# A change to a kernel

A Trainium2 kernel in raw Bass. Each change is traced through the code before it is run; then its result is given, and at the end why.

## The inputs

From the reference program:

~~~python
kernel_name = 'mk_flamingo_gated_d4_seqx_r8_c74a87'
~~~

The reference program's inputs, by name, type and shape:

~~~text
x: float32 [16, 128, 256]
ctx_2048: float32 [16, 128, 256]
mask_BxS2_bk0: bool [16, 128]
g_xattn: float32 [4]
g_ffn: float32 [4]
L0_xattn_decay: float32 []
L0_xattn_W_in: float32 [256, 256]
L0_xattn_b_in: float32 [256]
L0_xattn_W_out: float32 [256, 256]
L0_xattn_b_out: float32 [256]
L0_xattn_gamma: float32 [256]
L0_xattn_beta: float32 [256]
L0_ffn_weight: float32 [256, 256]
L0_ffn_scale_weight: float32 [256]
L0_ffn_bias: float32 [256]
L1_ffn_router_w: float32 [16, 256]
L1_ffn_w_gate: float32 [16, 256, 176]
L1_ffn_w_up: float32 [16, 256, 176]
L1_ffn_w_down: float32 [16, 176, 256]
L1_ffn_sh_gate: float32 [256, 704]
L1_ffn_sh_up: float32 [256, 704]
L1_ffn_sh_down: float32 [704, 256]
L1_ffn_sh_gate_w: float32 [256, 1]
L2_xattn_Wq: float32 [256, 256]
L2_xattn_Wk: float32 [256, 256]
L2_xattn_Wv: float32 [256, 256]
L2_ffn_wa: float32 [256, 16]
L2_ffn_rg: float32 [16, 256, 128]
L2_ffn_rgb: float32 [16, 128]
L2_ffn_rw1: float32 [16, 256, 128]
L2_ffn_rb1: float32 [16, 128]
L2_ffn_rw2: float32 [16, 128, 256]
L2_ffn_rb2: float32 [16, 256]
L2_ffn_sg: float32 [2, 256, 128]
L2_ffn_sgb: float32 [2, 128]
L2_ffn_sw1: float32 [2, 256, 128]
L2_ffn_sb1: float32 [2, 128]
L2_ffn_sw2: float32 [2, 128, 256]
L2_ffn_sb2: float32 [2, 256]
L3_xattn_gamma: float32 []
L3_ffn_gate_weight: float32 [16, 256]
L3_ffn_expert_bias: float32 [16]
L3_ffn_gate_proj: float32 [16, 128, 256]
L3_ffn_up_proj: float32 [16, 128, 256]
L3_ffn_down_proj: float32 [16, 256, 128]
L3_ffn_shared_gate: float32 [128, 256]
L3_ffn_shared_up: float32 [128, 256]
L3_ffn_shared_down: float32 [256, 128]
~~~

## The kernel

This version passes the check below. Parts that the changes do not touch are left out, as marked.

~~~python
import itertools
from contextlib import ExitStack
import concourse.bass as bass
from concourse import mybir
F32 = mybir.dt.float32
BF16 = mybir.dt.bfloat16
I32 = mybir.dt.int32
U8 = mybir.dt.uint8
ALU = mybir.AluOpType
ACT = mybir.ActivationFunctionType
AX = mybir.AxisListType
ds = bass.ds
P = 128
NB = 16
D = 256
C = D // P
NE = 16
W = D + 8
# ... lines 19 to 25 left out
ROUTED = -(-((4 * NB * P + NE * (P - 1)) // P) // 8) * 8
# ... lines 27 to 31 left out
class Chain:
    def __init__(self, eng, sem, base=0):
        self.eng, self.sem, self.base, self.n = eng, sem, base, 0
    def __call__(self, ins):
        ins.then_inc(self.sem, 1)
        self.n += 1
        self.eng.wait_ge(self.sem, self.base + self.n)
        return ins
def flat(ap):
    return ap.rearrange("p a b -> p (a b)")
# ... lines 42 to 83 left out
def _build(nc, io, top):
# ... lines 85 to 87 left out
    bank = [top.enter_context(nc.psum_tensor(f"bank{i}", [P, 512], F32)) for i in range(8)]
# ... lines 89 to 104 left out
    rows = sb("rows", [P, 2, 4, D])
# ... lines 106 to 110 left out
    small, at = {"mask": sb("mask", [P, NB, P], U8), "l2_b2": sb("l2_b2", [P, D])}, 0
# ... lines 112 to 124 left out
    turns_past = sb("turns_past", [P, 2, 4], I32)
# ... lines 126 to 132 left out
    slots_in, slots_out, bias_rows = io["slots_in"], io["slots_out"], io["bias_rows"]
# ... lines 134 to 138 left out
    ctxT_loaded, pack_loaded, late_loaded, rest_loaded = (
        top.enter_context(nc.semaphore(n)) for n in ("ctxT_loaded", "pack_loaded", "late_loaded", "rest_loaded"))
    moe_loaded = [top.enter_context(nc.semaphore(f"moe_loaded{i}")) for i in range(3)]
    out_stored = top.enter_context(nc.semaphore("out_stored"))
# ... lines 143 to 148 stand in the diff
    zero_runs = (30, 24, 12)
    def write_zeros(eng, stage):
        of_lane = slots_in.rearrange("(p r) d -> p (r d)", p=P).rearrange("p (k n) -> p k n", n=PIECE)
        nothing = gbias[:].bitcast(F32)[:, 0:PIECE].unsqueeze(1)
# ... lines 153 to 168 left out
    KV_SETUP, KV_LINEAR, KV_ATTENTION, KV_HEADS = range(0, 8), range(8, 10), range(10, 12), range(12, NB)
# ... lines 170 to 173 left out
    def kv_place(home):
        return (row_space[:, 4 * D:6 * D], row_space[:, 6 * D:8 * D], flat(small["l0_win"]), flat(small["l0_wout"]),
                flat(small["l0_w"]))[home]
    def kv_product(out, n):
        for c in range(C):
            last = nc.tensor.matmul(out[:].rearrange("p (s d) -> p s d", s=2), ctxT[:, n, c, :], w_kv[:, :, c, :],
                                    start=(c == 0), stop=(c == C - 1))
        last.then_inc(kv_done, 1)
    def kv_store(act, out, n):
        home = kv_home[n]
        act.wait_ge(kv_done, n + 1)
        if kv_uses(home, n):
            act.wait_ge(kv_stored[home], kv_uses(home, n))
        nc.scalar.copy(kv_place(home), out[:]).then_inc(kv_copied, 1)
        act.wait_ge(kv_copied, n + 1)
        act.dma_start(io["kv"][:, n, :], kv_place(home)).then_inc(kv_stored[home], 16)
# ... lines 190 to 194 left out
    def carver(layer=None):
        names = [k for k, _ in PACKED]
        begin, end = (sum(n for _, n in PACKED[:names.index(k)]) for k in ("l0_gamma", "l1_router"))
        space, at, limit = (pack, [begin], end) if layer == 1 else (weights, [18 * (C * 2 * 128 + D)], WEIGHTS)
# ... lines 199 to 216 left out
    def setup_and_decay(measure, root, stats_ready, rooted, zeroed):
        with ExitStack() as st:
            sem = lambda n: nc.alloc_semaphore(f"l0a_{n}")
            x_in = [sem(f"x_in{i}") for i in range(4)]
            ctx_in = [sem(f"ctx_in{i}") for i in range(4)]
            (cleared, gates_ready, own, cw_ready, based, beta_added, sums_done, sumT_ready, in_done, inT_ready,
             s_done, s_copied, spread, summed, g_ready, x_ready, w_ready) = (
                sem(n) for n in ("cleared", "gates", "own", "cw", "based", "beta", "sums", "sumT", "in", "inT",
# ... lines 225 to 252 left out
            def _(act):
# ... lines 254 to 267 left out
                nc.scalar.copy(summary, bank[1][0:NB, D:2 * D]).then_inc(s_copied, 1)
# ... lines 269 to 271 left out
            def _(pool):
# ... lines 273 to 275 left out
                pool.iota(numbers_i[:], pattern=[[1, ROUTED]], base=0, channel_multiplier=0).then_inc(cleared, 1)
                pool.iota(lanes_i[:], pattern=[[0, 4]], base=1, channel_multiplier=1).then_inc(cleared, 1)
                pool.iota(base_i[:], pattern=[[NB * P, NE]], base=1, channel_multiplier=0).then_inc(cleared, 1)
# ... lines 279 to 283 left out
                nc.gpsimd.affine_select(out=ident[:], in_=ident[:], compare_op=ALU.not_equal, fill=1.0, base=0,
                                        pattern=[[-1, P]], channel_multiplier=1).then_inc(cleared, 1)
# ... lines 286 to 418 left out
    def linear(measure, root, stats_ready, rooted, kept, blocked):
        with ExitStack() as st:
            sem = lambda n: nc.alloc_semaphore(f"l0f_{n}")
# ... lines 422 to 424 left out
            XT, Y = bank[0:2], bank[2:6]
# ... lines 426 to 444 left out
            def _(pe):
                def turn(b):
# ... lines 447 to 466 left out
            def _(act):
# ... lines 468 to 472 left out
                for b in range(NB):
# ... lines 474 to 476 left out
                    nc.scalar.copy(flat(xT[:, b % 2]), XT[b % 2][:, 0:D]).then_inc(xT_ready, 1)
# ... lines 478 to 499 left out
    def masked_attention(measure, root, stats_ready, rooted, kept, blocked):
        carve = carver(1)
        with ExitStack() as st:
            sem = lambda n: nc.alloc_semaphore(f"l1a_{n}")
            (normed, turned, xT_ready, s_ready, m_ready, shift_ready, exp_ready, e_turned, eT_ready, y_ready, own,
             factor_ready, added) = (sem(n) for n in ("normed", "turned", "xT", "s", "m", "shift", "exp", "et", "eT",
# ... lines 506 to 510 left out
            total = carve([P, 2])
            factor = carve([P, 4])
            bias_part = [carve([P, NE]).bitcast(BF16) for _ in range(3)]
            b_parted, b_own, b_out = (sem(n) for n in ("b_part", "b_own", "b_out"))
            block = st.enter_context(nc.Block())
            XT, S, ET, Y = bank[0:2], bank[2:4], bank[4:6], bank[6:8]
# ... lines 517 to 542 left out
            def _(pe):
                pe.wait_ge(ctxT_loaded, 16)
                def turn(b):
# ... lines 546 to 583 left out
            def _(act):
# ... lines 585 to 587 left out
                def copy_x(b):
# ... lines 589 to 591 left out
                    nc.scalar.copy(flat(xT[:, b % 2]), XT[b % 2][:, 0:D]).then_inc(xT_ready, 1)
                def exps(b):
# ... lines 594 to 597 left out
                    nc.scalar.activation(e[:, b % 2, :], score[:, b % 2, :], ACT.Exp, scale=-1.0,
                                         bias=shift[:, b % 2:b % 2 + 1],
                                         accum_out=total[:, b % 2:b % 2 + 1]).then_inc(exp_ready, 1)
# ... lines 601 to 610 left out
            def _(dve):
# ... lines 612 to 626 left out
                def invert(b):
                    nc.vector.reciprocal(factor[:, b % 4:b % 4 + 1], total[:, b % 2:b % 2 + 1]).then_inc(own, 1)
# ... lines 629 to 658 left out
    def many_heads(tiles, scattered):
        H, HD, G, W, N = 32, 8, 4, 32, 8
        ROOT_SCALE = 8192.0
        carve = carver()
        with ExitStack() as st:
            sem = lambda n: nc.alloc_semaphore(f"l2a_{n}")
            (normed, turned, xT_ready, p_ready, squared, sum_ready, root_ready, scaled, qk_turned, q_spread, k_ready,
             lg_ready, v_ready, s_ready, e_ready, pv_done, pvT_ready, turned_back, i_ready, o_ready, added, own,
             pool_own, tri_ready, sel_ready, cnt_copied, placed, route_own, mask_ready, row_added, var_ready, rstd_ready, mean_ready, l_ready, r_normed, cleared, counted) = (
                sem(n) for n in ("normed", "turned", "xT", "p", "sq", "sum", "root", "scaled", "qkt", "q", "k", "lg",
# ... lines 669 to 675 stand in the diff
            sq = flat(small["l0_win"])
            qk = small["l0_wout"]
            pvT = flat(small["l0_w"])
            mean = [carve([P, 2 * H]) for _ in range(2)]
# ... lines 680 to 683 left out
            rowmask = carve([P, 4])
            v = [carve([P, C, G * 4, W]) for _ in range(2)]
            e = carve([P, C * G, 4, P])
            inv = carve([P, H])
            o = carve([P, H, HD])
# ... lines 689 to 705 left out
            block = st.enter_context(nc.Block(no_gpsimd_drain=True))
            S, PV, PROJ, T = bank[0:4], bank[4], bank[5:7], bank[7]
            place = lambda c: slice(2 * HD * c, 2 * HD * c + HD)
            iterations = range(-6, NB + 3)
            def there(b):
                return 0 <= b < NB
            @block.sync
            def _(sp):
# ... lines 714 to 720 stand in the diff
                                         ).then_inc(kv_in[n % 4], 16)
                gu, dn, _, _, shared_dn = moe_views(2)
                gu, each = flat(gu.rearrange("p e c i -> p e (c i)")), C * 2 * MOE[2]["I"]
                sp.dma_start(gu[:, NB * each:], io["l2_gu"][:, NB * each:]).then_inc(moe_loaded[1], 16)
# ... lines 725 to 732 left out
            def _(pool):
                nc.gpsimd.memset(rowmask[:], 1.0).then_inc(mask_ready, 1)
                for i in range(2):
                    nc.gpsimd.memset(v[i][:], 0.0).then_inc(mask_ready, 1)
                pool.wait_ge(mask_ready, 3)
# ... lines 738 to 755 stand in the diff
                        pool.wait_ge(placed, 2)
                    pool.indirect_dma_start(out=slots_in, in_=xn_wide[:, t, :], in_offset=None,
                                            out_offset=bass.IndirectOffsetOnAxis(ap=row_in[:, t, i:i + 1], axis=0)
                                            ).then_inc(scattered, 16)
                sent = itertools.product(range(MIDDLE), range(2))
                def rstds(b):
                    pool.wait_ge(var_ready, b + 5)
                    nc.gpsimd.tensor_tensor(rr[:, b % 2, :], vv[:, b % 2, :], neg_half[:, 0:2],
                                            ALU.pow).then_inc(rstd_ready, 1)
                def roots(b):
# ... lines 766 to 769 left out
                    step(nc.gpsimd.tensor_scalar(y[:].bitcast(I32), m[:].bitcast(I32), -0.5, float(0x5f3759df),
                                                 ALU.mult, ALU.add))
                    for i, three in enumerate((3.0, 12.0, 768.0)):
# ... lines 773 to 778 left out
                    last.then_inc(root_ready, 1)
                    pool.wait_ge(root_ready, b + 1)
                for b in iterations:
                    if -4 <= b <= NB + 1:
# ... lines 783 to 788 stand in the diff
            def _(pe):
                def small_results_taken(b):
                    if there(b - 3):
                        pe.wait_ge(l_ready, b - 2)
# ... lines 793 to 801 left out
                def scores(b, c):
# ... lines 803 to 805 left out
                    for g in range(G):
                        rows = slice(32 * g, 32 * g + 32)
                        if N * b + G * c + g >= 4:
                            pe.wait_ge(e_ready, N * b + G * (c - 1) + g + 1)
                        nc.tensor.matmul(S[g][:], kT[b % 2][rows, c, :],
                                         qm[b % 2][rows, c].rearrange("p j q -> p (j q)"), start=True, stop=True,
                                         tile_position=(32 * g, 0)).then_inc(s_ready, 1)
                def values(b, c):
                    pe.wait_ge(e_ready, N * b + G * (c + 1))
# ... lines 815 to 859 left out
                def count(b):
                    if b == count_in:
                        pe.wait_ge(l_ready, b - 2)
                        chosen = rt["sel"][:, 0:MIDDLE]
                        pe.wait_ge(tri_ready, 2)
                        pe.wait_ge(sel_ready, 1)
                        nc.tensor.matmul(T[:, D + NE:D + NE + n_counts], rt["before"], flat(chosen), start=True,
# ... lines 867 to 874 left out
                                                stop=(c == C - 1))
                    last.then_inc(lg_ready, 1)
                def project(b):
                    pe.wait_ge(xT_ready, b + 1)
# ... lines 879 to 887 stand in the diff
                        values(b - 1, 1)
                    if there(b + 1):
                        turn_qk(b + 1)
                    if there(b - 1):
# ... lines 892 to 895 left out
                        turn_x(b)
                    if there(b):
                        values(b, 0)
                    if there(b - 3):
# ... lines 900 to 905 stand in the diff
                def exps(b, c, g):
                    act.wait_ge(s_ready, N * b + G * c + g + 1)
                    if g == 0 and b:
                        act.wait_ge(pv_done, C * (b - 1) + c + 1)
                    nc.scalar.activation(e[:, G * c + g].rearrange("p j q -> p (j q)"), S[g][:], ACT.Exp,
                                         scale=HD ** -0.5 / ROOT_SCALE ** 2).then_inc(e_ready, 1)
                def copy_sums(b):
# ... lines 913 to 915 left out
                    nc.scalar.copy(pvT[:], PV[:]).then_inc(pvT_ready, 1)
                def copy_x(b):
# ... lines 918 to 922 left out
                    half = slice(0 if there(b + 3) else 1, 2 if there(b - 3) else 1)
                    nc.scalar.copy(xxT[:, half].rearrange("p i q -> p (i q)"),
                                   T[:, half.start * D:half.stop * D]).then_inc(xT_ready, 1)
                def copy_v(b):
                    if there(b + 1):
                        if b >= 1:
                            act.wait_ge(pv_done, C * b)
                        for c in range(C):
                            nc.scalar.copy(v[(b + 1) % 2][:, c, :, place(c)],
                                           kv[:, b + 1, 1, c * P:(c + 1) * P].rearrange("p (h d) -> p h d", d=HD)
# ... lines 933 to 935 left out
                        nc.scalar.activation(second_logits[:, b - 3, :], T[:, D:D + NE], ACT.Exp, scale=-1.0
                                             ).then_inc(l_ready, 1)
                def square(b):
                    if b:
# ... lines 940 to 953 stand in the diff
                            exps(b, *divmod(n, G))
                        if n == 1 and there(b - 1):
                            copy_sums(b - 1)
                        if n == 5 and (there(b + 3) or there(b - 3)):
                            copy_x(b)
                        if n == 7 and (there(b + 1) or there(b - 3)):
# ... lines 960 to 972 stand in the diff
                    else:
                        dve.wait_ge(row_added, 4 * b + i)
                    nc.vector.scalar_tensor_tensor(x[:, b, :], rows[:, b % 2, i, :], weight[:, b, i:i + 1],
                                                   x[:, b, :], ALU.mult, ALU.add).then_inc(row_added, 1)
                means = itertools.count(1)
# ... lines 978 to 994 left out
                def squares_sum(b):
# ... lines 996 to 998 left out
                    nc.vector.tensor_reduce(mean[b % 2][:], sq.rearrange("p (h d) -> p h d", d=HD), AX.X,
                                            ALU.add).then_inc(own, 1)
                def mean_of_squares(b):
                    m = mean[b % 2]
                    dve.wait_ge(own, b + 1)
                    nc.vector.tensor_scalar(m[:], m[:], 1.0 / HD, 1e-6, ALU.mult, ALU.add).then_inc(sum_ready, 1)
                def scale(b, i):
# ... lines 1006 to 1009 left out
                    raw = (PROJ[b % 2][:, 0:D], kv[:, b, 0, :])[i]
                    nc.vector.tensor_tensor(qk[:, i].rearrange("p (h d) -> p h d", h=H),
                                            raw.rearrange("p (h d) -> p h d", d=HD),
                                            rn[b % 2][:, i * H:(i + 1) * H].unsqueeze(2).broadcast_to([P, H, HD]),
# ... lines 1014 to 1019 stand in the diff
                                            T[:, 0:D].rearrange("p (c q) -> p c q", c=C).unsqueeze(2)
                                            .broadcast_to([P, C, 4, P]),
                                            rowmask[:].unsqueeze(1).unsqueeze(3).broadcast_to([P, C, 4, P]),
                                            ALU.mult).then_inc(q_spread, 1)
                    nc.vector.tensor_copy(flat(kT[b % 2]), T[:, D:2 * D]).then_inc(k_ready, 1)
                each = PV[:].rearrange("p (h w) -> p h w", w=2 * HD)
                def invert(b):
                    dve.wait_ge(turned_back, b + 1)
                    nc.vector.reciprocal(inv[:], each[:, :, HD]).then_inc(i_ready, 1)
                def divide(b):
                    dve.wait_ge(i_ready, b + 1)
                    nc.vector.tensor_tensor(o[:].rearrange("p (c k) d -> p k c d", c=C),
                                            each[:, :, 0:HD].rearrange("p (k c) d -> p k c d", c=C),
                                            inv[:].rearrange("p (k c) -> p k c", c=C).unsqueeze(3)
                                            .broadcast_to([P, 4 * G, C, HD]), ALU.mult).then_inc(o_ready, 1)
                def finish(b):
                    dve.wait_ge(o_ready, b + 1)
                    nc.vector.scalar_tensor_tensor(x[:, b, :], flat(o), tg_x[:, 2:3], x[:, b, :], ALU.mult,
# ... lines 1038 to 1055 left out
                def norms(b):
                    if -4 <= b <= NB + 1:
                        dve.wait_ge(rstd_ready, b + 5)
# ... lines 1059 to 1108 left out
    def channel_heads(rt, scattered):
        H, HD, L = 8, 16, D
        G, N, AHEAD, SB, TB = 4, 8, 14, 3, 3
        carve = carver()
        with ExitStack() as st:
            sem = lambda n: nc.alloc_semaphore(f"l3a_{n}")
            (factors, normed, k_ready, v_ready, s_ready, m_ready, m_turned, xm_ready, st_ready, e_ready, pv_done,
# ... lines 1116 to 1118 left out
             late_rooted) = (
                sem(n) for n in ("f", "normed", "k", "v", "s", "m", "mt", "xm", "st", "e", "pv", "pvc", "ot", "i", "o",
# ... lines 1121 to 1125 left out
            rows_in = [sem(f"rows{i}") for i in range(len(loads))]
            half = carve([P, 2])
# ... lines 1128 to 1152 left out
            block = st.enter_context(nc.Block(no_gpsimd_drain=True))
            S, ST, PV, T = bank[0:SB], bank[SB:SB + TB], bank[6], bank[7]
# ... lines 1155 to 1186 left out
            def _(sp):
                of_token = slots_out[0:NB * P * 4].rearrange("(t p i) d -> p t i d", p=P, i=4)
                for i, (t0, t1) in enumerate(loads):
                    sp.dma_start(pairs_of[:, t0:t1], of_token[:, t0:t1, 0:2, :]).then_inc(rows_in[i], 16)
# ... lines 1191 to 1193 left out
            def _(pool):
# ... lines 1195 to 1217 left out
                nc.gpsimd.memset(half[:], 1.0).then_inc(mask_ready, 1)
                nc.gpsimd.memset(minus[:], 0.0).then_inc(mask_ready, 1)
                for i in range(2):
                    nc.gpsimd.memset(v[i][:], 1.0).then_inc(mask_ready, 1)
                pool.wait_ge(mask_ready, 4)
                for g in range(G):
                    rows = slice(32 * g, 32 * g + 32)
                    nc.gpsimd.affine_select(out=half[rows], in_=half[rows], compare_op=ALU.is_ge, fill=0.0, base=0,
                                            pattern=[[-HD, 2]], channel_multiplier=1).then_inc(mask_ready, 1)
                    nc.gpsimd.affine_select(out=minus[rows], in_=minus[rows], compare_op=ALU.not_equal, fill=-1.0,
                                            base=-HD, pattern=[[HD, 2]], channel_multiplier=1).then_inc(mask_ready, 1)
                pool.wait_ge(mask_ready, 4 + 2 * G)
                for g in range(G):
                    rows = slice(32 * g, 32 * g + 32)
                    nc.gpsimd.affine_select(out=half[rows], in_=half[rows], compare_op=ALU.is_ge, fill=0.0,
                                            base=HD - 1, pattern=[[HD, 2]], channel_multiplier=-1
# ... lines 1234 to 1241 left out
                for i in range(2):
                    sign = 1 - 2 * i
                    nc.gpsimd.affine_select(out=rt["order"][:, i], in_=rt["order"][:, i], compare_op=ALU.is_gt, fill=0.0,
                                            base=0, pattern=[[sign, 4], [-sign, 4]], channel_multiplier=0
# ... lines 1246 to 1293 left out
            def _(pe):
# ... lines 1295 to 1315 left out
                    nc.tensor.matmul(T[:, L + NE:L + NE + n], rt["before"][:], flat(chosen), start=True, stop=True)
# ... lines 1317 to 1356 left out
                def pair(t):
# ... lines 1358 to 1376 left out
                    for j in range(2):
                        for bs, ns in queries:
                            qh, g = divmod(ns, G)
                            rows = slice(32 * g, 32 * g + 32)
# ... lines 1381 to 1385 left out
                        for b, n in keys:
                            c, g = divmod(n, G)
                            rows = slice(32 * g, 32 * g + 32)
# ... lines 1389 to 1399 left out
                for q in range(4):
                    for g in range(G):
                        rows = slice(32 * g, 32 * g + 32)
# ... lines 1403 to 1479 left out
            def _(dve):
# ... lines 1481 to 1537 left out
                def divide(b):
# ... lines 1539 to 1544 left out
                    for j in range(2):
                        own_rows = slice(HD * j, HD * j + HD)
                        nc.vector.tensor_tensor(
                            o[:].rearrange("p (k w) -> p k w", w=32)[:, :, own_rows],
                            T[:, j * L:(j + 1) * L].rearrange("p (k w) -> p k w", w=32)[:, :, own_rows],
                            inv[:, j].unsqueeze(2).broadcast_to([P, 2 * G, HD]), ALU.mult).then_inc(o_ready, 1)
# ... lines 1551 to 1628 left out
        rt = {name: carve(shape) for name, shape in (
            ("scores", [P, 2 * NB * PAD]), ("row", [P, 2, NB]), ("sel", [P, NB, NE]), ("acc", [P, NE * NB]),
            ("go_on", [P, NE * NB]), ("tiles", [P, 3, NE]), ("before", [P, P]))}
# ... lines 1632 to 1688 left out
    def choose(layer, dve, step, rt, t0, t1, sel_ready):
        k, n, sl = MOE[layer]["k"], t1 - t0, slice(t0, t1)
        prob, rep = rt["prob"], rt["rep"]
        for i in range(t0, t1):
            nc.vector.max(best[:, i, :], prob[:, i, 0:NE]).then_inc(step.sem, 1)
# ... lines 1694 to 1696 left out
        dve.wait_ge(step.sem, step.base + step.n)
        step(nc.vector.memset(best[:, sl, k:8], FILL))
        for i in range(t0, t1):
            nc.vector.match_replace(rep[:, i, :], best[:, i, :], prob[:, i, :], TAKEN).then_inc(step.sem, 1)
# ... lines 1701 to 1703 left out
        dve.wait_ge(step.sem, step.base + step.n)
# ... lines 1705 to 1707 left out
    def share_out(layer, step, rt, t0, t1):
        n, sl = t1 - t0, slice(t0, t1)
        total, w = rt["row"][:, 0, sl], comb[:, sl, 0:NE]
# ... lines 1711 to 1723 left out
    def place_tokens(layer, dve, step, rt, t0, t1, counted, PRE, CNT, placed):
# ... lines 1725 to 1727 left out
        base = rt["tiles"][:, 2, :]
# ... lines 1729 to 1733 left out
        step(nc.vector.tensor_tensor_scan(flat(acc), flat(go_on), flat(CNT), 0.0, ALU.mult, ALU.add))
        step(nc.vector.tensor_tensor(slot[:, sl], PRE, base.unsqueeze(1).broadcast_to([P, n, NE]), ALU.add))
        step(nc.vector.tensor_tensor(base, base, acc[:, :, n - 1], ALU.add))
# ... lines 1737 to 1741 left out
        for t in range(t0, t1):
            nc.vector.max(best[:, t, :], slot[:, t, :]).then_inc(step.sem, 1)
# ... lines 1744 to 1746 left out
        dve.wait_ge(step.sem, step.base + step.n)
# ... lines 1748 to 1750 left out
    def rank_experts(layer, dve, step, rt):
        routed = shape_of(layer)[1]
        count, cum, spare = (rt["tiles"][:, i, :] for i in range(3))
        go_on = rt["go_on"].rearrange("p (e t) -> p e t", e=NE)
        step(nc.vector.tensor_tensor(cum, spare, expert_base[:], ALU.subtract))
        step(nc.vector.tensor_scalar(cum, cum, 1.0 / P, None, ALU.mult))
        step(nc.vector.tensor_tensor(go_on, cum.unsqueeze(2).broadcast_to([P, NE, NB]),
                                     numbers[:, 0:NB].unsqueeze(1).broadcast_to([P, NE, NB]), ALU.is_gt))
        yield
        step(nc.vector.tensor_reduce(count, go_on, AX.X, ALU.add))
# ... lines 1761 to 1776 stand in the diff
                                     ident[0:NE, 0:NE].unsqueeze(1).broadcast_to([NE, 2, NE]), ALU.mult))
        step(nc.vector.tensor_reduce(column, own_column, AX.X, ALU.add))
        step(nc.vector.tensor_scalar(past[:, 0, 0:routed], numbers[0:NE, 0:routed], column[:, 0:1], None, ALU.is_ge))
        step(nc.vector.tensor_scalar(past[:, 1, 0:routed], numbers[0:NE, 0:routed], column[:, 0:1], column[:, 1:2],
                                     ALU.is_ge, ALU.mult))
    def ranks_of(rt):
        big = rt["scores"][0:NE, :]
        at = 2 * NE
        return (big[:, 0:at].rearrange("p (i e) -> p i e", i=2), big[:, at:at + 2],
                big[:, at + 2:at + 2 + 2 * ROUTED].rearrange("p (i n) -> p i n", i=2))
    def list_tiles(layer, dve, step, rt, LIST):
        routed = shape_of(layer)[1]
        mine, owner = own_slot[:, 0:routed], rt["owner"][:, 0:routed]
        step(nc.vector.tensor_scalar(owner[0:1], LIST[0:1, 0, 0:routed], NE - 1.0, None, ALU.min))
        step(nc.vector.tensor_tensor(mine, numbers[:, 0:routed], LIST[:, 1, 0:routed], ALU.add))
        step(nc.vector.tensor_scalar(mine, mine, NE * NB - 1.0, None, ALU.min))
        yield
        step(nc.vector.tensor_copy(tile_expert[:, 0:routed], owner[0:1]))
        step(nc.vector.tensor_copy(tile_block[:, 0:routed], mine[0:1]))
        step(nc.vector.tensor_scalar(mine, mine, float(P), lanes[:, layer:layer + 1], ALU.mult, ALU.add))
# ... lines 1797 to 1804 left out
    def shape_of(layer):
        m = MOE[layer]
        routed = (m["k"] * NB * P + NE * (P - 1)) // P
        return m["k"], routed
    def make_before(pool, rt, tri_ready):
        nc.gpsimd.memset(rt["before"][:], 1.0).then_inc(tri_ready, 1)
        pool.wait_ge(tri_ready, 1)
        nc.gpsimd.affine_select(out=rt["before"][:], in_=rt["before"][:], compare_op=ALU.is_gt, fill=0.0, base=0,
                                pattern=[[1, P]], channel_multiplier=-1).then_inc(tri_ready, 1)
    def mixture(layer, rt, carve, t0, scattered, late=0):
        m = MOE[layer]
        I, parts = m["I"], m["parts"]
        k, total = shape_of(layer)
        gu_w, dn_w, kp, shared_gu, shared_dn = moe_views(layer)
        func = ACT.Gelu if layer == 2 else ACT.Silu
        U = 4 if layer == 1 else 8
        UX = 16 if layer == 3 else U
        turns = total // UX - 1
        fronted = layer > 1
        R = 17 if layer == 1 else 16
        router = small[f"l{layer}_router"]
        with ExitStack() as st:
            sem = lambda n: nc.alloc_semaphore(f"m{layer}_{n}")
            (turned, xT_ready, gu_ready, sg_ready, h_ready, h_turned, hT_ready, y_ready, y_copied) = (
                sem(n) for n in ("turned", "xT", "gu", "sg", "h", "ht", "hT", "y", "yc"))
            loaded = [sem(f"loaded{i}") for i in range(UX)]
            stored = [sem(f"stored{i}") for i in range(U)]
            picked, totalled, places = (sem(n) for n in ("picked", "totalled", "places"))
            ranked, listed = sem("ranked"), sem("listed")
            list_at = {1: 43, 2: 11, 3: 6}[layer]
            LIST = bank[6][:, 0:2 * ROUTED].rearrange("p (i n) -> p i n", i=2)
            route_own, sel_ready, counted, tri_ready, placed, tiles_listed = (
                sem(n) for n in ("r_own", "sel", "counted", "tri", "placed", "tiles"))
            normed, f_turned, f_xT, l_ready, taken, to_act, act_done, marked = (
                None if fronted else sem(n)
                for n in ("normed", "f_turned", "f_xT", "l", "taken", "ta", "act", "marked"))
            (sh_turned, sh_xT, sh_gu, sh_gated, sh_h, sh_used, sh_added, sh_based) = (
                sem(n) for n in ("s_turned", "s_xT", "s_gu", "s_gated", "s_h", "s_used", "s_added", "s_based"))
# ... lines 1843 to 1849 left out
            block = st.enter_context(nc.Block(no_gpsimd_drain=True))
            GU, HT, Y, XT = bank[0:2], bank[2:4], bank[4:6], bank[6:8]
# ... lines 1852 to 1854 left out
            if layer == 3:
                row_home = (weights[:, 0:NB * D].rearrange("p (t d) -> p t d", t=NB), xn,
                            ctxT[:].rearrange("p t c q -> p t (c q)"), ctx[:])
                of_token = slots_out[0:NB * P * 4].rearrange("(t p i) d -> p t i d", p=P, i=4)
                last_in = [sem(f"last_in{i}") for i in range(4)]
                early_in = [None] + [sem(f"early_in{i}") for i in range(1, 4)]
                added, diag_ready, mixed = (sem(n) for n in ("added", "diag", "mixed"))
# ... lines 1862 to 1886 left out
            staged = None if fronted else sem("staged")
# ... lines 1888 to 1896 left out
            ahead = NB // 2
# ... lines 1898 to 1901 left out
            class Tile:
# ... lines 1903 to 1910 left out
                def count_dma(self, ring, plus=1):
                    turn = (self.c // ring + plus) * 16
# ... lines 1913 to 1929 left out
            def _(pool):
# ... lines 1931 to 1946 left out
                for n in range(total):
                    pool.wait_ge(y_copied, n + 3)
                    pool.wait_ge(places, n + 1)
                    pool.indirect_dma_start(out=slots_out, in_=y[:, n % U, :], in_offset=None,
                                            out_offset=bass.IndirectOffsetOnAxis(ap=y_rows[:, n % U:n % U + 1], axis=0)
                                            ).then_inc(stored[n % U], 16)
            @block.sync
            def _(sp):
# ... lines 1955 to 1960 left out
                def load(n):
                    sp.reg_load(held, n.of(tile_block))
                    at = sp.snap(held, min_val=0, max_val=NE * NB - 1)
# ... lines 1964 to 1969 left out
                for c in range(UX):
                    load(Tile(c))
                with sp.Fori(0, turns) as j:
                    for c in range(UX, 2 * UX):
# ... lines 1974 to 1979 stand in the diff
                                       for half, top in enumerate((-(-total // U), total // U)))
                        for u in range(U):
                            sp.wait_ge(stored[u], past if u < total % U else short)
                        if i:
                            sp.dma_start(row_home[i], of_token[:, :, i, :]).then_inc(early_in[i], 16)
                        else:
                            for q in range(4):
                                few = slice(4 * q, 4 * q + 4)
                                sp.dma_start(row_home[0][:, few], of_token[:, few, 0, :]).then_inc(last_in[q], 16)
# ... lines 1989 to 1991 left out
                    for u in range(U):
                        sp.wait_ge(stored[u], -(-(total - u) // U) * 16)
                    sp.wait_ge(out_stored, 16 * len(STORES))
            @block.tensor
            def _(pe):
                def route_turn(b):
                    pe.wait_ge(normed, b + 1)
                    if b > ahead:
                        pe.wait_ge(taken, b)
                    elif 2 <= b < ahead:
# ... lines 2002 to 2014 left out
                if not fronted:
# ... lines 2016 to 2020 left out
                    pe.wait_ge(taken, ahead)
# ... lines 2022 to 2059 left out
                def shared_down(n, j=None):
                    p, i = chunks[n]
                    pe.wait_ge(sh_h, n + 1 if j is None else j * pieces + (n + 1))
                    for u in range(2):
# ... lines 2064 to 2069 left out
                        else:
                            rows = slice(u * rest, (u + 1) * rest)
# ... lines 2072 to 2075 left out
                def count(g):
                    if layer < 3:
                        pe.wait_ge(tri_ready, 2)
# ... lines 2079 to 2082 left out
                    nc.tensor.matmul(PRE[g].rearrange("p t e -> p (t e)"), rt["before"][:], flat(chosen), start=True,
                                     stop=True)
# ... lines 2085 to 2150 left out
                def step(n):
                    if n.there():
                        turn_x(n)
                    if (n - 1).there():
                        gate_up(n - 1, expert(n - 1))
                    if n.there():
                        fetch_expert(n)
                    if (n - 2).there():
                        turn_h(n - 2)
                    if (n - 3).there():
                        down(n - 3, expert(n - 3))
                each_step(pe, step)
                if layer == 3:
                    for q, t in enumerate(TURNED):
                        if q == 6:
                            pe.wait_ge(y_copied, total + 2)
# ... lines 2167 to 2173 left out
            def _(act):
                lg = rt["lg"]
                def front_copy(b):
                    act.wait_ge(f_turned, b + 1)
                    if b >= 2:
                        act.wait_ge(l_ready, b - 1 if b < ahead else b)
                    nc.scalar.copy(flat(front_x(b)), front_T(b)[:, 0:D]).then_inc(f_xT, 1)
# ... lines 2181 to 2187 left out
                if not fronted:
                    act.wait_ge(l_ready, ahead)
# ... lines 2190 to 2236 left out
                def step(n):
                    for part, n in ((copy_x, n), (route_gate, n - 1), (copy_h, n - 2)):
                        if n.there():
                            part(n)
# ... lines 2241 to 2431 left out
    def front():
        with nc.cleanup_on_exit():
            measured, rooted, mean_own, stats_ready = (
                nc.alloc_semaphore(n) for n in ("measured", "rooted", "mean_own", "stats_ready"))
            blocked = row_space.rearrange("p (t m) -> p t m", t=NB)
            half = lambda i: slice(8 * (i % 2), 8 * (i % 2) + 8)
# ... lines 2438 to 2462 left out
def kernel(**inputs):
# ... lines 2464 to 2467 left out
    def rows(a):
# ... lines 2469 to 2517 left out
    for name, a in arrays.items():
        a = np.ascontiguousarray(a)
        sent[f"in_{name}"] = a
        io[name] = nc.dram_tensor(f"in_{name}", a.shape, mybir.dt.from_np(a.dtype), kind="ExternalInput").ap()
    io["out"] = nc.dram_tensor("out_x", [P, NB, D], F32, kind="ExternalOutput").ap()
    io["slots_in"] = nc.dram_tensor("slots_in", [NE * NB * P, W], F32, kind="Internal").ap()
    io["slots_out"] = nc.dram_tensor("slots_out", [ROUTED * P, D], F32, kind="Internal").ap()
    io["kv"] = nc.dram_tensor("kv", [P, NB, 2 * D], F32, kind="Internal").ap()
    io["bias_rows"] = nc.dram_tensor("bias_rows", [3, NE * 2 * P], BF16, kind="Internal").ap()
# ... lines 2527 to 2529 left out
~~~

## The check

Each version is built for the chip and then run in the instruction-level simulator with its race detector on. The run must end, and the outputs must be finite and agree with the reference within bounds. A version can fail by a data race, a semaphore race, a deadlock, NaN or inf, wrong values, a read of memory that it has not written, or a refusal by the build. The simulator fills memory that was never written with NaN and refuses most reads of bytes that still belong to an earlier tile. The race detector takes semaphore waits and drains, with what follows from them, as order. Queue order serves between TensorE's matmuls and transposes, except in the row-tile case below; on another engine it does not order a compute instruction's write after an earlier compute instruction's read, whatever the distance. It also counts as data races, when nothing orders them, two engines on one PSUM bank and 32-partition quadrant, reads included; two matmuls from different row tiles of one tiling mode into one bank and quadrant; and two Pool instructions in which different Q7 cores both read or both write the same 16 partitions, the cores being counted from each operand's start partition. A wait on an engine's compute instruction covers its earlier compute instructions. Most reads of SBUF or PSUM bytes last written under another tensor's name are refused, padding included.

## Change 1, to the kernel above

~~~diff
--- before.py
+++ after.py
@@ -143,6 +143,7 @@
     zeroed = top.enter_context(nc.semaphore("zeroed"))
     gbias_cleared, gbias_loaded, bias_raw_loaded = (
         top.enter_context(nc.semaphore(n)) for n in ("gbias_cleared", "gbias_loaded", "bias_raw_loaded"))
+    first_rows = [top.enter_context(nc.semaphore(f"first_rows{u}")) for u in range(2)]
     kv_done, kv_copied = (top.enter_context(nc.semaphore(n)) for n in ("kv_done", "kv_copied"))
     kv_stored = [top.enter_context(nc.semaphore(f"kv_stored{i}")) for i in range(5)]
     PIECE, PIECES = 1024, NE * NB * W // 1024
@@ -669,7 +670,7 @@
                                  "v", "s", "e", "pv", "pvT", "back", "i", "o", "added", "own", "pown", "tri", "sel",
                                  "cntc", "placed", "rown", "mk", "rowadd",
                                  "var", "rstd", "mean", "lready", "rnormed", "clr", "counted"))
-            ready = [sem(f"ready{u}") for u in range(2)]
+            ready = first_rows
             kv_in = [sem(f"kv_in{i}") for i in range(4)]
             kv = weights[:, 0:NB * 2 * D].rearrange("p (t s d) -> p t s d", t=NB, s=2)
             of_token = slots_out[0:NB * P * 4].rearrange("(t p i) d -> p t i d", p=P, i=4)
@@ -714,7 +715,7 @@
                 for b in range(NB):
                     if b >= 2:
                         sp.wait_ge(row_added, 4 * (b - 1))
-                    sp.dma_start(rows[:, b % 2], of_token[:, b]).then_inc(ready[b % 2], 16)
+                        sp.dma_start(rows[:, b % 2], of_token[:, b]).then_inc(ready[b % 2], 16)
                     for n in ((), (0, 1), ())[b] if b < 3 else (b - 1,):
                         if n < KV_HEADS.start:
                             sp.dma_start(kv[:, n], io["kv"][:, n, :].rearrange("p (s d) -> p s d", s=2)
@@ -738,18 +739,18 @@
                 for i in range(2):
                     for c in range(C):
                         nc.gpsimd.memset(v[i][:, c, :, 2 * HD * c + HD], 1.0).then_inc(mask_ready, 1)
-                pool.wait_ge(mask_ready, 7)
-                for g in range(G):
-                    rm = rowmask[32 * g:32 * g + 32]
-                    nc.gpsimd.affine_select(out=rm, in_=rm, compare_op=ALU.is_ge, fill=0.0, base=0,
-                                            pattern=[[-HD, 4]], channel_multiplier=1).then_inc(mask_ready, 1)
-                pool.wait_ge(mask_ready, 11)
-                for g in range(G):
-                    rm = rowmask[32 * g:32 * g + 32]
-                    nc.gpsimd.affine_select(out=rm, in_=rm, compare_op=ALU.is_ge, fill=0.0, base=HD - 1,
-                                            pattern=[[HD, 4]], channel_multiplier=-1).then_inc(mask_ready, 1)
-                pool.wait_ge(mask_ready, 15)
-                make_before(pool, rt, tri_ready)
+                def bound_mask():
+                    pool.wait_ge(mask_ready, 7)
+                    for g in range(G):
+                        rm = rowmask[32 * g:32 * g + 32]
+                        nc.gpsimd.affine_select(out=rm, in_=rm, compare_op=ALU.is_ge, fill=0.0, base=0,
+                                                pattern=[[-HD, 4]], channel_multiplier=1).then_inc(mask_ready, 1)
+                    pool.wait_ge(mask_ready, 11)
+                    for g in range(G):
+                        rm = rowmask[32 * g:32 * g + 32]
+                        nc.gpsimd.affine_select(out=rm, in_=rm, compare_op=ALU.is_ge, fill=0.0, base=HD - 1,
+                                                pattern=[[HD, 4]], channel_multiplier=-1).then_inc(mask_ready, 1)
+                    pool.wait_ge(mask_ready, 15)
                 step = Chain(pool, pool_own)
                 def scatter(t, i):
                     if (t, i) == (0, 0):
@@ -783,6 +784,9 @@
                         rstds(b)
                     if there(b + 2):
                         roots(b + 2)
+                    if b == -4:
+                        bound_mask()
+                        make_before(pool, rt, tri_ready)
                     for t, i in itertools.islice(sent, scatter_in.get(b, 0)):
                         scatter(t, i)
             @block.tensor
@@ -879,9 +883,12 @@
                     if b >= 2:
                         pe.wait_ge(scaled, 2 * (b - 2) + 1)
                     product(PROJ[b % 2][:, 0:D], xT[:, 0], "l2_wq").then_inc(p_ready, 1)
-                for n in KV_HEADS:
+                ahead = iter(KV_HEADS)
+                for n in itertools.islice(ahead, 2):
                     kv_product(S[n % 4], n)
                 for b in iterations:
+                    if b == 0:
+                        pe.wait_ge(kv_copied, NB)
                     if there(b):
                         scores(b, 0)
                     if there(b - 1):
@@ -900,6 +907,8 @@
                         route_logits(b)
                     if there(b + 3):
                         project(b + 3)
+                        for n in itertools.islice(ahead, 1):
+                            kv_product(S[n % 4], n)
                     count(b)
             @block.scalar
             def _(act):
@@ -940,14 +949,18 @@
                         act.wait_ge(sum_ready, b)
                     if b < KV_HEADS.start:
                         act.wait_ge(kv_in[b % 4], 16 * (b // 4 + 1))
+                    else:
+                        act.wait_ge(kv_copied, NB)
                     nc.scalar.activation(sq[:, D:2 * D], kv[:, b, 0, :], ACT.Square).then_inc(squared, 1)
                     act.wait_ge(p_ready, b + 1)
                     nc.scalar.activation(sq[:, 0:D], PROJ[b % 2][:, 0:D], ACT.Square).then_inc(squared, 1)
-                for n in KV_HEADS:
-                    act.wait_ge(kv_done, n + 1)
-                    nc.scalar.copy(flat(kv[:, n]), S[n % 4][:]).then_inc(kv_copied, 1)
+                ahead = iter(KV_HEADS)
+                def copy_ahead(most):
+                    for n in itertools.islice(ahead, most):
+                        act.wait_ge(kv_done, n + 1)
+                        nc.scalar.copy(flat(kv[:, n]), S[n % 4][:]).then_inc(kv_copied, 1)
+                copy_ahead(2)
                 act.wait_ge(mask_ready, 7)
-                act.wait_ge(kv_copied, NB)
                 for b in iterations:
                     for n in range(N):
                         if there(b):
@@ -960,13 +973,13 @@
                             copy_v(b)
                     if there(b + 3):
                         square(b + 3)
+                        copy_ahead(1)
             @block.vector
             def _(dve):
                 nc.vector.memset(mv[:], 1.0).then_inc(cleared, 1)
                 nc.vector.memset(rt["prob"], FILL).then_inc(cleared, 1)
                 nc.vector.memset(best[:], FILL).then_inc(cleared, 1)
                 dve.wait_ge(cleared, 3)
-                dve.wait_ge(mask_ready, 15)
                 def add_row(b, i):
                     if i == 0:
                         dve.wait_ge(ready[b % 2], 16 * (b // 2 + 1))
@@ -1014,6 +1027,8 @@
                                             ALU.mult).then_inc(scaled, 1)
                 def spread(b):
                     dve.wait_ge(qk_turned, b + 1)
+                    if b == 0:
+                        dve.wait_ge(mask_ready, 15)
                     if b >= 2:
                         dve.wait_ge(s_ready, N * (b - 1))
                     nc.vector.tensor_tensor(qm[b % 2][:],
@@ -1761,16 +1776,17 @@
         step(nc.vector.tensor_tensor_scan(cum, ones[:, 0:NE], count, 0.0, ALU.mult, ALU.add))
         step(nc.vector.tensor_scalar(spare, count, -1.0, float(NB), ALU.mult, ALU.add))
         yield
-        if layer == 3:
-            turns = -(-routed // 8)
+        if layer != 2:
+            turn = 4 if layer == 1 else 8
+            turns = -(-routed // turn)
             begun = rt["go_on"][:, 0:4 * turns].rearrange("p (e j) -> p e j", j=turns)
             need = rt["go_on"][:, 4 * turns:4 * turns + 4]
-            step(nc.vector.tensor_scalar(need, cum[:, NE - 4:NE], 1.0 / 8, None, ALU.mult))
+            step(nc.vector.tensor_scalar(need, cum[:, NE - 4:NE], 1.0 / turn, None, ALU.mult))
             step(nc.vector.tensor_tensor(begun, need.unsqueeze(2).broadcast_to([P, 4, turns]),
                                          numbers[:, 0:turns].unsqueeze(1).broadcast_to([P, 4, turns]), ALU.is_gt))
             step(nc.vector.tensor_reduce(need, begun, AX.X, ALU.add))
             nc.vector.tensor_scalar(turns_past[:, 0, :], need, 16.0, None, ALU.mult)
-            step(nc.vector.tensor_scalar(turns_past[:, 1, :], need, float(routed // 8), 16.0, ALU.min, ALU.mult))
+            step(nc.vector.tensor_scalar(turns_past[:, 1, :], need, float(routed // turn), 16.0, ALU.min, ALU.mult))
             yield
         own_column, column, past = ranks_of(rt)
         step(nc.vector.tensor_tensor(own_column, rt["tiles"][0:NE, 1:3, :],
@@ -1974,6 +1990,14 @@
                         load(Tile(c, j))
                 for c in range(UX * (turns + 1), total):
                     load(Tile(c))
+                if layer == 1:
+                    past, short = (sp.value_load(turns_past[0:1, half, 3:4], min_val=16 * k * NB // U, max_val=16 * top)
+                                   for half, top in enumerate((-(-total // U), total // U)))
+                    for u in range(U):
+                        sp.wait_ge(stored[u], past if u < total % U else short)
+                    of_rows = slots_out[0:NB * P * 4].rearrange("(t p i) d -> p t i d", p=P, i=4)
+                    for b in range(2):
+                        sp.dma_start(rows[:, b], of_rows[:, b]).then_inc(first_rows[b], 16)
                 if layer == 3:
                     for i in (3, 2, 1, 0):
                         past, short = (sp.value_load(turns_past[0:1, half, 3 - i:4 - i], min_val=32, max_val=16 * top)
~~~

### Trace

1. The hunks in order.
- New top-level semaphores `first_rows[0..1]`; in `many_heads`, `ready = first_rows`.
- SP in `many_heads`: the load into `rows[:, b % 2]` now runs only for b >= 2.
- Pool: the `rowmask` selects become `bound_mask()`. That call and `make_before` (`rt["before"]`, `tri_ready`) move to trip b == -4.
- PE: `kv_product` for n = 12, 13 before the loop, n = 14, 15 after `project`, into `S[n % 4]` = bank 0..3. New `pe.wait_ge(kv_copied, NB)` at b == 0.
- ACT: the copies into `kv[:, n]` are split the same way. The wait `kv_copied >= NB` moves into `square` for b >= 12.
- DVE: `mask_ready >= 15` moves into `spread(0)`.
- `rank_experts`: `turns_past` is also written for layer 1, with turn = 4.
- `mixture`, SP, layer 1: `value_load` of `turns_past`, waits on `stored[u]`, two loads from `slots_out` into `rows`.

2. `first_rows` counts. `mixture(1)` raises each by 16. `add_row` waits `ready[b % 2] >= 16 * (b // 2 + 1)`: b = 0 needs 16, b = 2 needs 32, b = 15 needs 128. For b = 2 the SP load follows `row_added >= 4`, which comes after the wait for 16 has passed. Slot 1 gets 1 + 7 increments of 16, giving 128. One DMA is in flight per semaphore, so each wait has one way to be met.

3. PE and ACT order. `there(b + 3)` first holds at b = -3. PE issues kv 12, kv 13, `project(0)`, kv 14 (bank 2), `project(1)`, kv 15 (bank 3). ACT issues copies 12, 13, `square(0)`, copy 14 (`kv_done >= 15`), `square(1)`, copy 15 (`kv_done >= 16`). Does PE need anything behind copy 14 before issuing kv 14? Before it stand `project(0)` (`xT_ready >= 1`) and the `turn_x` calls. `copy_x(-3)` runs at n == 5 of trip -3, ahead of `square(0)`. For kv 15, `project(1)` needs `copy_x(-2)`, which follows copy 14, and kv 14 is issued by then. No cycle forms.

4. Banks 0 to 3. `scores(0, 0)` writes `S[g]` with no `e_ready` wait, because `N * b + G * c + g >= 4` is false for g = 0..3. ACT's copies read those banks. `pe.wait_ge(kv_copied, NB)` stands ahead of `scores(0, 0)` and 16 is reached only by copy 15. Each of the four products has its own bank, and each copy waits for its `kv_done`.

5. Readers of `kv[:, 12..15]`. `square(12)` now waits `kv_copied >= 16`. `copy_v(11)` reads `kv[:, 12, 1]` after `square(12)` of trip 9 on the same queue. `scale(b, 1)` on DVE has its waits left out. It reads `rn`, which descends from `squared` through `sum_ready` and `root_ready`, and `squared` for b = 12 follows the new wait.

6. Pool. `mask_ready` counts 3, then 7, 11, 15 as before; ACT's wait for 7 is still met by the four memsets. At b = -4 Pool runs `rstds(-4)` (`var_ready >= 1`) before `bound_mask()`. DVE no longer waits for 15 at its start, so `var_ready` is not blocked. `spread(0)` reads `rowmask` behind `mask_ready >= 15`. It comes after `turn_qk(0)` at trip -1, and Pool's trip -4 needs nothing from it. `count` waits `tri_ready >= 2` before reading `rt["before"]`.

7. Shapes for layer 1. The value of k is left out. The change's `min_val=16 * k * NB // U` and the existing `min_val=32` say nothing exact about it. The view `(t p i)` with i = 4, the four `add_row` calls per block and ROUTED = 80 from k = 4 all point to k = 4. Then routed = (8192 + 2032) // 128 = 79, turns = 20, `begun` takes 80 columns and `need` 4 of the 256 in `go_on`. `numbers[:, 0:20]` fits in 80.

8. The written values. `need[3]` = ceil(`cum[15]` / 4), where `cum[15]` is the number of occupied tiles, between 64 and 79. `past` = 16·need, at most 320; `short` = 16·min(need, 19), at most 304. These match `max_val` 320 and 304, and `min_val` 256. With 79 % 4 = 3, `stored[0..2]` end at 320 and `stored[3]` at 304, so the waits can be met. For `cum[15]` = 70: need = 18, wait 288, tiles 0..71 stored, which covers every occupied tile.

9. Is `turns_past` written before SP reads it? The write sits in `rank_experts`, ahead of the steps that produce `past` for the ranks, then `LIST`, then `tile_block`. The unchained write of half 0 is covered by the chained write of half 1 that follows it. SP's `load` reads `tile_block`, behind a wait that is left out, and the `value_load` comes after all the loads.

10. Can a wait on `stored[u]` be met by different increments? Scatter n writes from `y[:, n % U]` after `y_copied >= n + 3`. Refilling slot u needs the earlier scatter from it finished; that wait is left out, and `count_dma` gives the matching value. With the slot refilled only after its store, one DMA is in flight per semaphore.

11. The new reads of `slots_out[0:1024]` (blocks 0 and 1) run while tiles beyond 4·need may still scatter into `slots_out`. Do those tiles hit rows below 8192? Token rows fill 0..8191. The destinations of empty lanes come from `y_rows`, computed in lines left out. `slots_out` has 10240 rows, 2048 more than the token rows, and each layer has its own `lanes[:, layer]` column; the printed lines show no write from an empty tile into the token range.

12. The write into `rows` now lands during `mixture(1)`. Does that block or an earlier one use those bytes? `rows = sb("rows", ...)` is its own allocation. `row_space` is defined in lines left out; `kv_place` indexes it up to 8·D, the exact size of `rows`, and `front` views it as `blocked`. It may therefore be a view of `rows`. Its printed uses are `kv_store` for n < 12 (read by a DMA counted on `kv_stored`) and the `blocked` view in `front`, all in the blocks before `mixture(1)`. The printed part of `mixture` does not name it. The SP loads follow the stores of this layer, long after those blocks; the waits on `kv_stored` are left out.

13. Layer 3 keeps turn = 8 and the same values. Its write of `turns_past` comes after SP's layer-1 read by a whole block, and after the `first_rows` increments that DVE waits on in `add_row`.

14. Weighing. No printed line shows a certain fault. The riskiest new access is the early load from `slots_out` into `rows`. It is closed by `sp.wait_ge(stored[u], past if u < total % U else short)` on the read side and by `ready[b % 2]` on the consumer side. What remains possible is a data race, through trailing scatters or an unseen use of `row_space`; neither appears in the printed code. The forecast is that the version passes.

Verdict before the run: it passes the check (chance of passing: 66 in 100).

### Result

The version failed with a data race.

~~~text
RaceCondition: Serialization hazard (Pool instruction with Q7 core 2 reading SBUF partitions 32-47 then Pool instruction with Q7 core 0 reading SBUF partitions 32-47): the earlier instruction is Pool instruction #256 and engine Pool is only synchronized with Pool instructions through #255 when the current instruction issues; two Q7 cores both reading, or both writing, the same 16 SBUF partitions at the same time can corrupt data and hang the Pool engine (seen on trn2 hardware). Make the Pool engine wait for the earlier instruction's completion before it issues the current one.
Earlier instruction:
I-4502 :  PL TensorTensor wait:S[l2a_var]>=1 out=[dt.float32@weights_set+23152:[[23808, 128], [1, 2]]] in=[dt.float32@weights_set+23148:[[23808, 128], [1, 2]], dt.float32@neg_half_set:[[64, 128], [1, 2]]] op=AluOpType.pow  update:S[l2a_rstd]++1
Current instruction:
I-4505 :  PL TensorScalarAffineSelect out=[dt.float32@weights_set+778560:[[23808, 32], [1, 4]]] in=[R[Pool_zero], dt.float32@weights_set+778560:[[23808, 32], [1, 4]]] base=0 pattern=[[-8, 4]] channel_multiplier=1 compare_op=AluOpType.is_ge fill_value=nan  update:S[l2a_mk]++1
~~~

## Trying a fix

The message names two Pool instructions, cut nowhere that matters. The earlier, I-4502 (#256), is `rstds(-4)`: a pow over 128 partitions from partition 0, so Q7 core 2 reads partitions 32-47. The current one, I-4505, starts at 778560 = 32 * 23808 + 16704, that is partition 32: the g = 1 select of the first loop in `bound_mask()`. Its cores are counted from its own start, so core 0 reads 32-47. The moved call under `if b == -4:` set this off; the selects formerly preceded every `rstds`. `pool.wait_ge(mask_ready, 7)` covers only the memsets, hence "through #255". Pool must wait for the pow to complete. `rstds` raises `rstd_ready` once per trip from -4, so the value is 1. A wait at the call keeps the new place of `bound_mask()`. Inside it, the two select loops are parted by the wait for 11, and the wait for 15 guards `make_before`. The similar selects in `channel_heads` have waits for 4 and 4 + 2 * G.

~~~diff
--- before.py
+++ after.py
@@ -786,4 +786,5 @@
                         roots(b + 2)
                     if b == -4:
+                        pool.wait_ge(rstd_ready, 1)
                         bound_mask()
                         make_before(pool, rt, tri_ready)
~~~

The wait makes #256 complete before any select issues. It can be met: at trip -4 exactly one `rstds` has been issued, and it needs only `var_ready >= 1`, which the DVE can raise without the mask. The pow and selects have no other ordering gap. What remains is a fault that this one hid, most likely the early load into `rows` if `row_space` shares its bytes, or a trailing scatter; these outweigh the risk of the wait. Chance of passing: 77 in 100.

The patched version passed the check.

The run confirms that `pool.wait_ge(rstd_ready, 1)` closes the reported pair, and the same wait covers the g = 2 and g = 3 selects. It cures the fault, though the patched version was not run on a chip. It gives up only the overlap of the pow with the selects; `bound_mask()` keeps its new place. The hidden fault that the forecast feared over `rows` or a trailing scatter was not reported.

## Why change 1 failed

The deciding rule is the check's: two Pool instructions in which different Q7 cores both read, or both write, the same 16 partitions need a completion between them, with cores counted from each operand's start partition. The Trainium skill, GPSIMD Engine Reference, agrees that consecutive Pool instructions are no barrier between cores. Before the change the selects stood ahead of the loop, and `pool.wait_ge(mask_ready, 15)` closed them before any `rstds`.

The trace in hindsight. Step 6 went wrong. It noted "At b = -4 Pool runs `rstds(-4)` (`var_ready >= 1`) before `bound_mask()`" and then tested only for deadlock and for the DVE and PE consumers. It did not ask whether two Pool instructions on different tensors need an order. The code prints an operand that each of them reads: the full-partition `vv[:, b % 2, :]` and `rowmask[32 * g:32 * g + 32]`. Step 14 is therefore false where it says "No printed line shows a certain fault" and where it leaves only trailing scatters and `row_space` as possible races. Its forecast of a pass is false with them.

Step 7 inferred k = 4 for layer 1, whose value is not printed, so 79 and the figures of step 8 remain inference. The accesses left open in steps 11 and 12 stand unchanged in the patched version, where the check reported no race.

To carry over. When a Pool compute instruction is moved, check the Pool instructions now before and after it. If the operands' start partitions give the same 16 partitions to different Q7 cores in two of them, and both read or both write those partitions, Pool must wait for the earlier one's completion before it issues the later, even for unrelated tensors.
